# A change to a kernel

A Trainium2 kernel in raw Bass. Each change is traced through the code before it is run; then its result is given, and at the end why.

## The kernel

This version passes the check below. Parts that the changes do not touch are left out, as marked.

~~~python
from contextlib import ExitStack
import numpy as np
import concourse.bass as bass
from concourse import mybir
F32 = mybir.dt.float32
ALU = mybir.AluOpType
ACT = mybir.ActivationFunctionType
AX = mybir.AxisListType.X
T = 128
C = 128
LN_EPS = 1e-5
class Steps:
# ... lines 13 to 15 left out
        self.orders = [[(name, lane) for group in groups for lane in ls for name in group.split()] for ls in lanes]
# ... lines 17 to 20 left out
        for sem in self.sems:
            eng.sem_inc(sem, self.per_trip)
    def did(self, name, lane):
        n = lane % len(self.sems)
        order = self.orders[n]
        assert order[self.next[n]] == (name, lane), (order[self.next[n]], name, lane)
        self.next[n] = (self.next[n] + 1) % self.per_trip
        return self.sems[n], 1
    def at(self, name, trip, lane, ago=0):
        n = lane % len(self.sems)
        place = self.orders[n].index((name, lane)) + 1
        return self.sems[n], trip * self.per_trip + (self.per_trip * (1 - ago) + place)
class Batch:
    def __init__(self, base, trip=None, turn=2):
        self.base, self.trip, self.turn, self.lane, self.slot = base, trip, turn, base % 2, base % 4
# ... lines 36 to 44 left out
class Stage:
    def __init__(self, sem, names):
        self.sem, self.names, self.next = sem, names.split(), 0
    def start(self, eng):
        eng.sem_inc(self.sem, 2 * len(self.names))
    def did(self, name):
        assert self.names[self.next] == name, (self.names[self.next], name)
        self.next = (self.next + 1) % len(self.names)
        return self.sem, 1
    def at(self, name, b, ago=0):
        per = len(self.names)
        return self.sem, b.times(per, (2 - ago) * per + self.names.index(name) + 1)
# ... lines 57 to 78 left out
    def sem(self, name):
        self.sems.append(self.nc.alloc_semaphore(f"{self.prefix}_{name}"))
        return self.sems[-1]
# ... lines 82 to 87 left out
def diagonal(buf, blocks, step, width, rows=128):
    whole = buf[:]
    return bass.AP(tensor=whole.tensor, offset=whole.offset,
                   ap=[[whole.ap[0][0], rows], [step, blocks], [1, width]])
def constants(nc, g, block_scope):
    m = Memory(nc, block_scope, "k")
    g.ident = m.sb("ident", [128, 128])
    g.tri = m.sb("tri", [128, 128])
    g.after = m.sb("after", [128, 128])
# ... lines 97 to 101 left out
    with nc.Block() as block:
# ... lines 103 to 107 left out
        def _(pool):
            for i, (buf, value) in enumerate([(g.ident, 0.0), (g.shift, 0.0), (g.tri, 1.0), (g.after, 1.0),
# ... lines 110 to 112 left out
            pool.affine_select(out=g.ident[:], in_=g.ident[:], compare_op=ALU.not_equal, fill=1.0,
# ... lines 114 to 126 left out
def both(m, name, shape):
    return [m.sb(f"{name}{lane}", shape) for lane in (0, 1)]
def row_statistics(v, vec, trip, l, stats, mv, carrier, src):
    v.bn_stats(stats, src).then_inc(*vec.did("stats", l))
# ... lines 131 to 137 left out
def linear_attention(nc, g):
    H, HD, M, R = 16, 8, 32, 2
    GROUPS, HALVES = 4, 2
    d = g.d
    with ExitStack() as stack:
# ... lines 143 to 168 left out
        loaded, zeroed, prep = m.sem("loaded"), m.sem("zeroed"), m.sem("prep")
# ... lines 170 to 189 left out
        NLOAD, NZERO = 16 * (4 + R + 8 + H), 5
        two = lambda ap: ap.rearrange("p a c -> p (a c)")
        many = lambda ap: ap.rearrange("p i h a t -> p (i h a t)")
        with nc.Block() as block:
            @block.sync
            def _(sp):
# ... lines 196 to 201 left out
                for p in range(4):
                    r = p % 2
                    rows = slice(32 * p, 32 * p + 32)
                    sp.dma_start(node[rows, :], row_bc(d["L0_attn_quad_nodes"][r:r + 1], 32)).then_inc(loaded, 16)
                    sp.dma_start(fweight[rows, 0:1], row_bc(d["L0_attn_quad_weights"][r:r + 1], 32)).then_inc(loaded, 16)
# ... lines 207 to 210 left out
                def step(at):
                    b = at(NORM)
                    if b:
                        src = flat(g.x[:, bass.ds(b.index if b.trip is None else sp.snap(b.index), 1), :])
                        sp.wait_ge(*pool_norm.at("xb", b, ago=2))
                        sp.dma_start(xin[b.lane][:], src).then_inc(x_in[b.lane], 16)
                pipeline(sp, g.NB, LAST + 1, step)
            @block.gpsimd
            def _(gp):
# ... lines 220 to 224 left out
                gp.wait_ge(zeroed, NZERO)
# ... lines 226 to 231 left out
                gp.wait_ge(zeroed, NZERO + 2)
# ... lines 233 to 306 left out
            def _(te):
# ... lines 308 to 311 left out
                te.wait_ge(zeroed, NZERO + 2)
                def scores(b, u):
                    for i2 in (0, 1):
                        for half in range(HALVES):
                            for a in (0, 1):
                                rows = slice(64 * a, 64 * a + 64)
                                mm = te.matmul(score[:, a, 2 * i2 + half], ef[b.lane][rows, 2 * u + i2, half, 1],
                                               ef[b.lane][rows, 2 * u + i2, half, 0], start=True, stop=True)
                    mm.then_inc(*pe_score.did(f"s{u}"))
                def step(at):
                    b = at(FEAT)
                    if b:
# ... lines 324 to 326 left out
                        for a in (0, 1):
                            mm = te.transpose(turned[:, a], qkv[b.lane][:, C * a:C * a + C], g.ident[:])
                        mm.then_inc(*pe_feat.did("qkT"))
                    b = at(LAST)
                    if b:
                        te.wait_ge(*act_out.at("oT", b))
                        for i in range(GROUPS):
                            mm = te.transpose(front[:, T * i:T * i + T], oT[b.lane][:, i], g.ident[:])
# ... lines 335 to 341 left out
                    if b:
# ... lines 343 to 348 left out
                        for half in range(HALVES):
                            for i in range(GROUPS):
                                rows = slice(32 * i, 32 * i + 32)
                                mm = te.matmul(feat[:, i, 2 * T * half:2 * T * half + 2 * T],
                                               omega[rows, half].rearrange("p a r m -> p (a r m)"),
                                               two(qkT[b.lane][rows]), start=True, stop=True)
                        mm.then_inc(*pe_feat.did("f"))
                    b = at(LAST)
                    if b:
                        te.wait_ge(*vec_out.at("att", b))
                        te.transpose(turned[:, 2], att[b.lane][:], g.ident[:]).then_inc(*pe_last.did("attT"))
# ... lines 360 to 370 left out
                    if b:
# ... lines 372 to 375 left out
                        for i in range(GROUPS):
                            for j in range(4):
                                rows = slice(32 * j, 32 * j + 32)
                                mm = te.matmul(feat[rows, 0, T * i:T * i + T], vpad[b.lane][:, 4 * i + j],
# ... lines 380 to 387 left out
                    if b:
# ... lines 389 to 391 left out
                        te.transpose(feat[:, 3, 0:T], xn[b.lane][:], g.ident[:]).then_inc(*pe_norm.did("xnT"))
# ... lines 393 to 492 left out
                pipeline(v, g.NB, LAST + 1, step)
def cross_attention(nc, g):
    H, HD, CD, S = 16, 64, g.d["ctx_512"].shape[2], g.d["ctx_512"].shape[1]
    PAIRS = H // 2
    HB = 6
    d = g.d
    with ExitStack() as stack:
        m = Memory(nc, stack, "ca")
        wqk = m.sb("wqk", [C, PAIRS, 2, CD])
        wvo = m.sb("wvo", [2 * CD, PAIRS, C])
        with ExitStack() as once:
            mo = Memory(nc, once, "cw")
            wq = mo.sb("wq", [C, H * HD])
            wk = mo.sb("wk", [CD, H * HD])
            wv = mo.sb("wv", [CD, H * HD])
            wo = mo.sb("wo", [2 * HD, PAIRS, C])
            wqT = mo.sb("wqT", [2 * HD, PAIRS, C])
            wkT = mo.sb("wkT", [2 * HD, PAIRS, CD])
            wvT = mo.sb("wvT", [2 * HD, PAIRS, CD])
            pw = mo.ps("pw", [128, 4, 512])
            pp = mo.ps("pp", [128, 4, 512])
            loaded, turned, copied, product = (mo.sem(n) for n in ("loaded", "turned", "copied", "product"))
            done = mo.sem("done")
            with nc.Block() as block:
                @block.sync
                def _(sp):
                    sp.dma_start(wq[:], d["L0_xattn_Wq"]).then_inc(loaded, 16)
                    sp.dma_start(wk[:], d["L0_xattn_Wk"]).then_inc(loaded, 16)
                    sp.dma_start(wv[:], d["L0_xattn_Wv"]).then_inc(loaded, 16)
                    sp.dma_start(wo[:], d["L0_xattn_Wo"].rearrange("(j p) n -> p j n", p=128)).then_inc(loaded, 16)
                @block.tensor
                def _(te):
                    te.wait_ge(loaded, 64)
                    for j in range(PAIRS):
                        mm = te.transpose(pw[:, j // 4, C * (j % 4):C * (j % 4) + C], wq[:, 128 * j:128 * j + 128],
                                          g.ident[:])
                    mm.then_inc(turned, 1)
                    for i, w in enumerate((wk, wv)):
                        for j in range(PAIRS):
                            mm = te.transpose(pw[:, 2 + i, CD * j:CD * j + CD], w[:, 128 * j:128 * j + 128],
                                              g.ident[0:CD, 0:CD])
                        mm.then_inc(turned, 1)
                    te.wait_ge(copied, 3)
                    for h in range(H):
                        rows = slice(64 * (h % 2), 64 * (h % 2) + 64)
                        mm = te.matmul(pp[:, h % 2, CD * (h // 2):CD * (h // 2) + CD], wqT[rows, h // 2],
                                       wkT[rows, h // 2], start=True, stop=True)
                    mm.then_inc(product, 1)
                    for h in range(H):
                        rows = slice(64 * (h % 2), 64 * (h % 2) + 64)
                        j = h // 2
                        if h == PAIRS:
                            te.wait_ge(done, 1)
                        bank = 2 + h % 2 if h < PAIRS else h % 2
                        mm = te.matmul(pp[rows, bank, C * (j % 4):C * (j % 4) + C],
                                       wvT[rows, j], wo[rows, j], start=True, stop=True)
                    mm.then_inc(product, 1)
                @block.vector
                def _(v):
                    v.wait_ge(turned, 1)
                    v.tensor_copy(wqT[:].rearrange("p j c -> p (j c)"), pw[:, 0:2].rearrange("p a c -> p (a c)")
                                  ).then_inc(copied, 1)
                    for i, w in enumerate((wkT, wvT)):
                        v.wait_ge(turned, 2 + i)
                        v.tensor_copy(w[:].rearrange("p j c -> p (j c)"), pw[:, 2 + i, 0:PAIRS * CD]
                                      ).then_inc(copied, 1)
                    v.wait_ge(product, 1)
                    v.tensor_scalar(wqk[:].rearrange("p j a c -> p a j c"),
                                    pp[:, 0:2, 0:PAIRS * CD].rearrange("p a (j c) -> p a j c", c=CD),
                                    HD ** -0.5, None, ALU.mult).then_inc(done, 1)
                    v.wait_ge(product, 2)
                    for a in (0, 1):
                        rows = slice(64 * a, 64 * a + 64)
                        for half in (0, 1):
                            bank = 2 + a if half == 0 else a
                            v.tensor_copy(wvo[rows, 4 * half:4 * half + 4],
                                          pp[rows, bank, 0:4 * C].rearrange("p (j c) -> p j c", c=C)
                                          ).then_inc(done, 1)
        bo = m.sb("bo", [T, C])
        eps = m.sb("eps", [128, 1])
# ... lines 573 to 579 stand in the diff
        probT = [m.sb(f"probT{l}", [S, 2, 2, 4, T]) for l in (0, 1)]
        oT = both(m, "oT", [2 * CD, PAIRS, T])
        go_ps = m.ps("go_ps", [128, PAIRS, T])
        turn_ps = m.ps("turn_ps", [128, 2, 4, T])
        score_ps = m.ps("score_ps", [128, 3, 512])
        y_ps = m.ps("y_ps", [128, 512])
        loaded, zeroed = m.sem("loaded"), m.sem("zeroed")
        t_in, c_in = m.lanes("t_in"), m.lanes("c_in")
        vec_norm = Stage(m.sem("vec_norm"), "stats mv xn")
        vec_soft = Stage(m.sem("vec_soft"), "max0 max1 sub0 sub1")
        vec_sum = Stage(m.sem("vec_sum"), "sum rsum")
        vec_out = Stage(m.sem("vec_out"), "x")
        act_norm = Stage(m.sem("act_norm"), "lnv rstd")
        act_turn = Stage(m.sem("act_turn"), "xnT")
        act_key = Stage(m.sem("act_key"), "gT")
        act_soft = Stage(m.sem("act_soft"), "exp")
        act_prob = Stage(m.sem("act_prob"), "pT0 pT1")
        act_out = Stage(m.sem("act_out"), "oT")
        pe_turn = Stage(m.sem("pe_turn"), "xnT")
        pe_key = Stage(m.sem("pe_key"), "g s")
        pe_prob = Stage(m.sem("pe_prob"), "pT0 pT1")
        pe_out = Stage(m.sem("pe_out"), "o y")
# ... lines 602 to 609 stand in the diff
        tail_ps = score_ps[:, 2, 0:(H - 2 * HB) * S].rearrange("p (h s) -> p h s", s=S)
        with nc.Block() as block:
            @block.sync
            def _(sp):
                sp.dma_start(bo[:], row_bc(d["L0_xattn_bo"])).then_inc(loaded, 16)
                sp.wait_ge(zeroed, NZERO)
                def step(at):
                    b = at(TURN)
                    if b:
# ... lines 619 to 626 stand in the diff
                        src = d["ctx_512"][bass.ds(index, 1)].rearrange("b s c -> (b s) c")
                        sp.wait_ge(*pe_out.at("o", b, ago=2))
                        sp.dma_start(ctx[b.lane][:], src).then_inc(c_in[b.lane], 16)
# ... lines 630 to 637 stand in the diff
                gp.wait_ge(loaded, 16)
                def step(at):
                    b = at(SUMS)
                    if b:
                        gp.wait_ge(*vec_sum.at("rsum", b))
                        gp.tensor_tensor(prob[b.slot][:], prob[b.slot][:],
                                         sm[b.lane][:, 1].unsqueeze(2).to_broadcast([T, H, S]), ALU.mult
                                         ).then_inc(*pool_prob.did("norm"))
                    b = at(NORM)
                    if b:
                        gp.wait_ge(*vec_norm.at("xn", b))
                        gp.tensor_tensor(one(b), one(b), bo[:], ALU.add).then_inc(*pool_norm.did("xb"))
                pipeline(gp, g.NB, OUT + 1, step, turn=4)
            @block.scalar
            def _(sc):
                sc.preload_act_table_set("natural_log_exp_and_others")
                for stage in (act_norm, act_turn, act_key, act_soft, act_prob, act_out):
                    stage.start(sc)
                sc.wait_ge(zeroed, NZERO)
                def heads(b, u):
                    sc.wait_ge(*pe_prob.at(f"pT{u}", b))
                    sc.activation(probT[b.lane][:, u].rearrange("s a j t -> s (a j t)"),
                                  turn_ps[0:S].rearrange("s a j t -> s (a j t)"), ACT.Copy
                                  ).then_inc(*act_prob.did(f"pT{u}"))
                def step(at):
                    b = at(OUT)
                    if b:
                        sc.wait_ge(*pe_out.at("o", b))
                        sc.activation(oT[b.lane][:].rearrange("p j t -> p (j t)"), go_ps[:].rearrange("p j t -> p (j t)"),
                                      ACT.Copy).then_inc(*act_out.did("oT"))
                    b = at(PROB)
                    if b:
                        sc.wait_ge(*pe_out.at("o", b, ago=2))
                        heads(b, 0)
                    b = at(TURN)
                    if b:
                        sc.wait_ge(*pe_turn.at("xnT", b))
                        sc.activation(xnT[b.lane][:], y_ps[:, C:C + T], ACT.Copy).then_inc(*act_turn.did("xnT"))
                    b = at(KEY)
                    if b:
                        sc.wait_ge(*pe_key.at("g", b))
                        sc.activation(gT[b.lane][:].rearrange("p j t -> p (j t)"), go_ps[:].rearrange("p j t -> p (j t)"),
                                      ACT.Copy).then_inc(*act_key.did("gT"))
                    b = at(PROB)
                    if b:
                        heads(b, 1)
                    b = at(SOFT)
                    if b:
                        sc.wait_ge(*vec_soft.at("sub1", b))
                        sc.activation(prob[b.slot][:], prob[b.slot][:], ACT.Exp).then_inc(*act_soft.did("exp"))
                    b = at(NORM)
                    if b:
                        l = b.lane
                        sc.wait_ge(*vec_norm.at("mv", b))
                        sc.activation(rstd[l][:, 0:1], mv[l][:, 1:2], ACT.Ln, bias=eps[:]).then_inc(*act_norm.did("lnv"))
                        sc.wait_ge(*act_norm.at("lnv", b))
                        sc.activation(rstd[l][:, 1:2], rstd[l][:, 0:1], ACT.Exp, scale=-0.5).then_inc(*act_norm.did("rstd"))
                pipeline(sc, g.NB, OUT + 1, step, turn=4)
            @block.tensor
            def _(te):
                for stage in (pe_turn, pe_key, pe_prob, pe_out):
                    stage.start(te)
                te.wait_ge(zeroed, NZERO)
# ... lines 701 to 707 stand in the diff
                    if b:
                        te.wait_ge(c_in[b.lane], b.loaded())
                        te.wait_ge(*act_prob.at("pT1", b))
                        if at(KEY + 1):
                            te.wait_ge(*act_key.at("gT", at(KEY + 1)))
                        for u in (0, 1):
                            for a in (0, 1):
                                mm = te.matmul(go_ps[CD * a:CD * a + CD, 4 * u:4 * u + 4].rearrange("p j t -> p (j t)"),
                                               ctx[b.lane][:], probT[b.lane][:, u, a].rearrange("s j t -> s (j t)"),
                                               start=True, stop=True)
                        mm.then_inc(*pe_out.did("o"))
                    b = at(PROB)
                    if b:
                        te.wait_ge(*pool_prob.at("norm", b))
                        te.wait_ge(*act_prob.at("pT1", b, ago=1))
                        heads(b, 0)
                    b = at(TURN)
                    if b:
                        te.wait_ge(*vec_norm.at("xn", b))
                        if at(OUT + 1):
                            te.wait_ge(*vec_out.at("x", at(OUT + 1)))
                        te.transpose(y_ps[:, C:C + T], xn[b.lane][:], g.ident[:]).then_inc(*pe_turn.did("xnT"))
                    b = at(KEY)
                    if b:
                        te.wait_ge(*act_turn.at("xnT", b))
                        if at(OUT):
                            te.wait_ge(*act_out.at("oT", at(OUT)))
                        for j in range(PAIRS):
                            mm = te.matmul(go_ps[:, j], wqk[:, j].rearrange("p a c -> p (a c)"), xnT[b.lane][:],
                                           start=True, stop=True)
                        mm.then_inc(*pe_key.did("g"))
                    b = at(PROB)
                    if b:
                        te.wait_ge(*act_prob.at("pT0", b))
                        heads(b, 1)
                    b = at(OUT)
                    if b:
                        te.wait_ge(*act_out.at("oT", b))
                        if at(TURN):
                            te.wait_ge(*act_turn.at("xnT", at(TURN)))
                        elif at(OUT + 1):
                            te.wait_ge(*vec_out.at("x", at(OUT + 1)))
                        for j in range(PAIRS):
                            mm = te.matmul(y_ps[:, 0:C], oT[b.lane][:, j], wvo[:, j], start=(j == 0), stop=(j == PAIRS - 1))
                        mm.then_inc(*pe_out.did("y"))
                    b = at(KEY)
                    if b:
                        te.wait_ge(t_in[b.lane], b.loaded(32))
# ... lines 756 to 764 stand in the diff
            def _(v):
                for stage in (vec_norm, vec_soft, vec_sum, vec_out):
                    stage.start(v)
                v.wait_ge(zeroed, NZERO)
                def step(at):
                    b = at(SOFT)
                    if b:
                        l = b.lane
                        two = lambda ap: ap[:, 0:2 * HB].rearrange("p (a h) -> p a h", a=2)
                        v.wait_ge(*pe_key.at("s", b))
                        v.tensor_reduce(two(mx[l]), wide_ps, AX, ALU.max).then_inc(*vec_soft.did("max0"))
                        v.tensor_reduce(mx[l][:, 2 * HB:H], tail_ps, AX, ALU.max).then_inc(*vec_soft.did("max1"))
                        v.wait_ge(*vec_soft.at("max0", b))
                        v.tensor_tensor(wide(prob[b.slot]), wide_ps,
                                        two(mx[l]).unsqueeze(3).to_broadcast([T, 2, HB, S]), ALU.subtract
                                        ).then_inc(*vec_soft.did("sub0"))
                        v.wait_ge(*vec_soft.at("max1", b))
                        v.tensor_tensor(tail(prob[b.slot]), tail_ps,
                                        mx[l][:, 2 * HB:H].unsqueeze(2).to_broadcast([T, H - 2 * HB, S]), ALU.subtract
                                        ).then_inc(*vec_soft.did("sub1"))
                    b = at(SUMS)
                    if b:
                        l = b.lane
                        v.wait_ge(*act_soft.at("exp", b))
                        v.wait_ge(*pool_prob.at("norm", b, ago=2))
                        v.tensor_reduce(sm[l][:, 0], prob[b.slot][:], AX, ALU.add).then_inc(*vec_sum.did("sum"))
                        v.wait_ge(*vec_sum.at("sum", b))
                        v.reciprocal(sm[l][:, 1], sm[l][:, 0]).then_inc(*vec_sum.did("rsum"))
                    b = at(NORM)
                    if b:
                        l = b.lane
                        v.bn_stats(stats[l][:], one(b)).then_inc(*vec_norm.did("stats"))
                        v.wait_ge(*vec_norm.at("stats", b))
                        v.memset(rstd[l][:, 1:2], 0.0)
                        v.bn_aggr(mv[l][:], stats[l][:]).then_inc(*vec_norm.did("mv"))
                    b = at(OUT)
                    if b:
                        v.wait_ge(*pe_out.at("y", b))
                        v.wait_ge(*pool_norm.at("xb", b))
                        v.tensor_tensor(one(b), one(b), y_ps[:, 0:C], ALU.add).then_inc(*vec_out.did("x"))
                    b = at(NORM)
                    if b:
                        l = b.lane
                        v.wait_ge(*act_norm.at("rstd", b))
                        v.wait_ge(*pe_turn.at("xnT", b, ago=2))
                        v.tensor_scalar(xn[l][:], one(b), mv[l][:, 0:1], rstd[l][:, 1:2], ALU.subtract, ALU.mult
                                        ).then_inc(*vec_norm.did("xn"))
                pipeline(v, g.NB, OUT + 1, step, turn=4)
QK_SCALE = 8.0
ROT_DIM = 64
def shape_tables():
    window, half = 64, np.arange(0, ROT_DIM, 2, dtype=np.float32)
    t = np.arange(T, dtype=np.float32)
    freqs = t[:, None] * (np.float32(1.0) / np.float32(10000.0) ** (half / ROT_DIM))[None, :]
    base = (half + 0.4 * ROT_DIM) / (1.4 * ROT_DIM)
    scale = base[None, :] ** ((t - T // 2) / float(window // 2))[:, None]
    rot = np.zeros((T, 2, 2, ROT_DIM), np.float32)
    for side, s in enumerate((scale * QK_SCALE, 1.0 / scale)):
        rot[:, side, 0] = np.concatenate([np.cos(freqs) * s] * 2, axis=-1)
        rot[:, side, 1] = np.concatenate([-np.sin(freqs) * s, np.sin(freqs) * s], axis=-1)
    return {"rot": rot}
def laid_out(inputs):
    return {"ctx_T": np.ascontiguousarray(np.swapaxes(np.asarray(inputs["ctx_512"]), 1, 2))}
def local_attention(nc, g, layer):
    H, HD = 8, ROT_DIM
    PAIRS, INNER, HALF = H // 2, H * HD, C // 2
    d = g.d
    first = layer == 0
    with ExitStack() as stack:
        m = Memory(nc, stack, f"l{layer}")
        wqkv = m.sb("wqkv", [C, 3, INNER])
        wo = m.sb("wo", [2 * HD, PAIRS, C])
        rot = m.sb("rot", [T, 2, 2, HD])
        qks = m.sb("qks", [T, 2, 2, HD])
        eps, lnscale = m.sb("eps", [128, 1]), m.sb("lnscale", [128, 1])
        stats, mv, rstd = both(m, "stats", [T, 6]), both(m, "mv", [T, 2]), both(m, "rstd", [T, 2])
        stats0, mv0, rstd0 = both(m, "stats0", [T, 6]), both(m, "mv0", [T, 2]), both(m, "rstd0", [T, 2])
        h, h2, hT = both(m, "h", [T, C]), both(m, "h2", [T, C]), both(m, "hT", [C, T])
        sq, rc, rs = (both(m, n, [T, 2, H, HD]) for n in ("sq", "rc", "rs"))
        ss = both(m, "ss", [T, 3, 2 * H])
        val = [m.sb(f"val{i}", [T, H, HD + 1]) for i in range(4)]
        qT, kT = both(m, "qT", [2 * HD, PAIRS, T]), both(m, "kT", [2 * HD, PAIRS, T])
        prob, probT = both(m, "prob", [T, 2, PAIRS, T]), both(m, "probT", [T, 2, PAIRS, T])
# ... lines 848 to 851 left out
        turn_ps = m.ps("turn_ps", [128, 2, PAIRS, T])
        score_ps = m.ps("score_ps", [128, 2, PAIRS, T])
        loaded, zeroed, prep = m.sem("loaded"), m.sem("zeroed"), m.sem("prep")
# ... lines 855 to 874 left out
        NZERO, NLOAD = 6, 16 * 9
        one = lambda ap, b: flat(ap[:, bass.ds(b.index, 1), :])
        wide = lambda ap: ap.rearrange("p a j t -> p (a j t)")
        with nc.Block() as block:
            @block.sync
            def _(sp):
# ... lines 881 to 888 left out
                sp.wait_ge(zeroed, NZERO)
# ... lines 890 to 940 left out
            def _(sc):
# ... lines 942 to 944 left out
                sc.wait_ge(zeroed, NZERO + 4)
                def step(at):
                    b = at(ATT)
                    if b:
                        sc.wait_ge(*pe_att.at("pv", b, ago=2))
                        for a in (0, 1):
                            sc.wait_ge(*pe_att.at(f"pT{a}", b))
                            sc.activation(probT[b.lane][:, a].rearrange("p j t -> p (j t)"),
                                          turn_ps[:, a].rearrange("p j t -> p (j t)"), ACT.Copy).then_inc(*act_att.did(f"pT{a}"))
# ... lines 954 to 960 left out
                    if b:
                        for a, (name, buf) in enumerate((("qT", qT), ("kT", kT))):
                            sc.wait_ge(*pe_score.at(name, b))
                            sc.activation(buf[b.lane][:].rearrange("p j t -> p (j t)"),
                                          turn_ps[:, a].rearrange("p j t -> p (j t)"), ACT.Copy).then_inc(*act_turn.did(name))
                    b = at(QKV)
                    if b:
                        sc.wait_ge(*pe_qkv.at("hT", b))
                        sc.activation(hT[b.lane][:], turn_ps[:, 0, 0], ACT.Copy).then_inc(*act_qkv.did("hT"))
                    b = at(ATT)
                    if b:
                        sc.wait_ge(*pe_att.at("attT", b))
                        sc.activation(attT[b.lane][:].rearrange("p j t -> p (j t)"),
                                      turn_ps[:, 1].rearrange("p j t -> p (j t)"), ACT.Copy).then_inc(*act_att.did("attT"))
                    b = at(SOFT)
                    if b:
                        l = b.lane
                        sc.wait_ge(*vec_max.at("max", b))
                        for a in (0, 1):
                            for j in range(PAIRS):
                                ex = sc.activation(prob[l][:, a, j], prob[l][:, a, j], ACT.Exp, bias=mx[l][:, a, j:j + 1])
                        ex.then_inc(*act_exp.did("exp"))
                    b = at(QKV)
                    if b:
                        sc.wait_ge(*pe_qkv.at("v", b))
                        sc.activation(val[b.slot][:, :, 0:HD], pv_ps[:, 0].rearrange("p (h e) -> p h e", e=HD), ACT.Copy
# ... lines 987 to 1011 left out
            def _(te):
# ... lines 1013 to 1015 left out
                te.wait_ge(zeroed, NZERO + 4)
                def step(at):
                    b = at(ATT)
                    if b:
# ... lines 1020 to 1024 left out
                        for a in (0, 1):
                            for j in range(PAIRS):
                                mm = te.transpose(turn_ps[:, a, j], prob[l][:, a, j], g.ident[:])
                            mm.then_inc(*pe_att.did(f"pT{a}"))
                        for a in (0, 1):
# ... lines 1030 to 1032 left out
                            for j in range(PAIRS):
                                mm = te.matmul(pv_ps[:, a, (HD + 1) * j:(HD + 1) * j + HD + 1], probT[l][:, a, j],
                                               val[b.slot][:, 2 * j + a], start=True, stop=True)
                        mm.then_inc(*pe_att.did("pv"))
                    b = at(SCORE)
                    if b:
# ... lines 1039 to 1042 left out
                        for a, name in enumerate(("qT", "kT")):
                            for j in range(PAIRS):
                                mm = te.transpose(turn_ps[:, a, j], rc[l][:, a, 2 * j:2 * j + 2].rearrange("p h e -> p (h e)"),
                                                  g.ident[:])
                            mm.then_inc(*pe_score.did(name))
                    b = at(QKV)
                    if b:
# ... lines 1050 to 1053 left out
                        te.transpose(turn_ps[:, 0, 0], h[l][:], g.ident[:]).then_inc(*pe_qkv.did("hT"))
                    b = at(ATT)
                    if b:
# ... lines 1057 to 1059 left out
                        for j in range(PAIRS):
                            mm = te.transpose(turn_ps[:, 1, j], att[b.lane][:, 128 * j:128 * j + 128], g.ident[:])
                        mm.then_inc(*pe_att.did("attT"))
                    b = at(SCORE)
                    if b:
# ... lines 1065 to 1067 left out
                        for j in range(PAIRS):
                            for a in (0, 1):
                                rows = slice(HD * a, HD * a + HD)
                                mm = te.matmul(score_ps[:, a, j], qT[l][rows, j], kT[l][rows, j], start=True, stop=True)
# ... lines 1072 to 1093 left out
            def _(v):
# ... lines 1095 to 1099 left out
                def step(at):
                    b = at(SOFT)
                    if b:
# ... lines 1103 to 1105 left out
                        v.tensor_tensor(prob[l][:].rearrange("p a j t -> p (a j) t"),
                                        score_ps[:].rearrange("p a j t -> p (a j) t"),
# ... lines 1108 to 1114 left out
                    if b:
                        l = b.lane
                        v.wait_ge(*vec_max.at("mask", b))
                        v.tensor_reduce(mx[l][:], prob[l][:], AX, ALU.max, negate=True
# ... lines 1119 to 1150 left out
                    if b:
                        l = b.lane
                        tab = lambda trig, part: rot[:, :, trig, part].unsqueeze(2).to_broadcast([T, 2, H, part.stop - part.start])
                        lo, hi, whole = slice(0, HD // 2), slice(HD // 2, HD), slice(0, HD)
# ... lines 1155 to 1173 left out
def gated_mlp(nc, g, layer):
    HID = g.d["L0_ffn_w2"].shape[1]
    CH = -(-HID // 128)
# ... lines 1177 to 1181 left out
    with ExitStack() as stack:
# ... lines 1183 to 1192 left out
        loaded, zeroed = m.sem("loaded"), m.sem("zeroed")
# ... lines 1194 to 1197 left out
        NZERO, NLOAD = 5, 16 * (6 + 2 * CH)
        with nc.Block() as block:
            @block.sync
            def _(sp):
                sp.wait_ge(zeroed, NZERO)
# ... lines 1203 to 1214 left out
                with sp.Fori(0, TRIPS) as trip:
                    for l in (0, 1):
                        b = sp.snap(trip * 4 + 2 * l)
                        src = g.hn[:, bass.ds(b, 2), :]
                        sp.wait_ge(*pe.at("hT", trip, l, ago=1))
                        sp.dma_start(hin[l][:], src).then_inc(h_in[l], 16)
# ... lines 1221 to 1227 left out
            def _(sc):
                act.start(sc)
                sc.wait_ge(zeroed, NZERO)
# ... lines 1231 to 1238 left out
            def _(te):
                pe.start(te)
                te.wait_ge(loaded, NLOAD)
                te.wait_ge(zeroed, NZERO)
                with te.Fori(0, TRIPS) as trip:
                    for l in (0, 1):
                        te.wait_ge(h_in[l], trip * 16 + 16)
                        te.wait_ge(*vec.at("y", trip, l, ago=1))
                        for i in (0, 1):
                            mm = te.transpose(ps[l][:, 3, T * i:T * i + T], hin[l][:, i], g.ident[:])
# ... lines 1249 to 1264 left out
            def _(v):
                vec.start(v)
                v.wait_ge(loaded, NLOAD)
                v.wait_ge(zeroed, NZERO)
# ... lines 1269 to 1297 left out
def mamba(nc, g):
    DIRS, TAPS, NH, HD, DS = 2, 4, 4, 64, 128
    DI = NH * HD
    PAIRS = DI // 128
# ... lines 1302 to 1307 left out
    with ExitStack() as stack:
# ... lines 1309 to 1320 left out
        with ExitStack() as once:
# ... lines 1322 to 1332 left out
            with nc.Block() as block:
                @block.sync
                def _(sp):
# ... lines 1336 to 1339 left out
                    for k, n in enumerate(names):
# ... lines 1341 to 1350 left out
                        heads = slice(NH * k, NH * k + NH)
# ... lines 1352 to 1374 left out
                def _(v):
# ... lines 1376 to 1381 left out
                    for h in range(HEADS):
                        v.tensor_scalar(ddiag[:, h], g.ident[:], dcol[:, h:h + 1], None, ALU.mult).then_inc(kept, 1)
                    bank = lambda b: pw[:, b].rearrange("p (a c) -> p a c", c=128)
                    v.wait_ge(turned, 1)
                    for k in range(DIRS):
                        for j in range(TAPS):
                            src = bank(4 * k + j)
                            v.tensor_scalar(wx[:, k, j].rearrange("p (a c) -> p a c", c=128), src[:, 0:2], nw[:, 0:1],
                                            None, ALU.mult).then_inc(kept, 1)
                            v.tensor_scalar(wbc[:, k, j], src[:, 2:4], nw[:, 0:1], None, ALU.mult).then_inc(kept, 1)
# ... lines 1392 to 1402 left out
                def _(te):
                    KEPT = HEADS + 2 * DIRS * TAPS
                    te.wait_ge(tap, DIRS * 4 * TAPS)
                    for k in range(DIRS):
                        for j in range(TAPS):
                            for a in range(4):
                                mm = te.transpose(pw[:, 4 * k + j, 128 * a:128 * a + 128], tapped[:, k, a, j], g.ident[:])
                    mm.then_inc(turned, 1)
                    te.wait_ge(kept, KEPT)
                    for k in range(DIRS):
                        for a in range(PAIRS):
                            te.transpose(pw[:, 0, 128 * (2 * k + a):128 * (2 * k + a) + 128], win[:, k, a], g.ident[:])
                        te.transpose(pw[:, 1, NH * k:NH * k + NH], wind[:, k], g.ident[0:NH, 0:NH])
                        mm = te.transpose(pw[:, 2, C * k:C * k + C], proj[:, k], g.ident[:])
# ... lines 1417 to 1439 left out
        zeroed = m.sem("zeroed")
# ... lines 1441 to 1452 left out
        with nc.Block() as block:
            @block.sync
            def _(sp):
                with sp.Fori(0, TRIPS) as trip:
                    for l in (0, 1):
                        src = flat(g.x[:, bass.ds(sp.snap(trip * 2 + l), 1), :])
                        sp.wait_ge(*vec.at("xb", trip, l, ago=1))
                        sp.dma_start(xin[l][:], src).then_inc(x_in[l], 16)
# ... lines 1461 to 1529 left out
            def _(te):
# ... lines 1531 to 1534 left out
                def turn(trip):
                    for l in (0, 1):
                        te.wait_ge(*vec_ahead.at("xn", trip, l))
                        te.transpose(ps[l][:, 1, 0:T], xn[l][:], g.ident[:]).then_inc(*pe_ahead.did("xT", l))
                def mix(trip, more):
# ... lines 1540 to 1572 left out
                    for l in (0, 1):
                        te.wait_ge(*act.at("sz", trip, l))
                        te.wait_ge(*vec.at("m", trip, l))
                        for h in range(HEADS):
                            rows = slice(64 * (h % 2), 64 * (h % 2) + 64)
                            mm = te.matmul(ps[l][rows, 2, T * (h // 2):T * (h // 2) + T],
# ... lines 1579 to 1692 left out
def context_attention(nc, g):
    H, HD, CD, S = 16, 8, g.d["ctx_512"].shape[2], g.d["ctx_512"].shape[1]
    GROUPS = 4
    SCALE = float(HD) ** -0.5
    d = g.d
    with ExitStack() as stack:
        m = Memory(nc, stack, "xa")
        wq, wk, wv, wo = m.sb("wq", [C, C]), m.sb("wk", [CD, C]), m.sb("wv", [CD, C]), m.sb("wo", [C, C])
# ... lines 1701 to 1706 left out
        ctxT, kT = both(m, "ctxT", [CD, S]), both(m, "kT", [C, S])
        kblock = both(m, "kblock", [C, 4, S])
        vpad = [m.sb(f"vpad{i}", [128, H, 32]) for i in range(4)]
        prob, probT = both(m, "prob", [T, H, S]), both(m, "probT", [128, H, T])
# ... lines 1711 to 1713 left out
        score_ps = m.ps("score_ps", [128, GROUPS, 512])
# ... lines 1715 to 1717 left out
        loaded, zeroed, prep, scaled, made = (m.sem(n) for n in ("loaded", "zeroed", "prep", "scaled", "made"))
# ... lines 1719 to 1730 left out
        pe_key = Stage(m.sem("pe_key"), "qkv s")
# ... lines 1732 to 1736 left out
        NZERO, NLOAD = 6, 8 * 16
        one = lambda b: flat(g.x[:, bass.ds(b.index, 1), :])
        with nc.Block() as block:
            @block.sync
            def _(sp):
                for buf, src in ((wq, d["L1_xattn_Wq"]), (wk, d["L1_xattn_Wk"]), (wv, d["L1_xattn_Wv"]),
# ... lines 1743 to 1745 left out
                    sp.dma_start(buf[:], src).then_inc(loaded, 16)
                def step(at):
                    b = at(TURN)
                    if b:
                        index = b.index if b.trip is None else sp.snap(b.index)
                        src = d["ctx_T"][bass.ds(index, 1)].rearrange("b c s -> (b c) s")
                        sp.wait_ge(*pe_key.at("qkv", b, ago=2))
                        sp.dma_start(ctxT[b.lane][:], src).then_inc(c_in[b.lane], 16)
                pipeline(sp, g.NB, OUT + 2, step, turn=4)
            @block.gpsimd
            def _(gp):
# ... lines 1757 to 1760 left out
                gp.wait_ge(zeroed, NZERO)
# ... lines 1762 to 1772 left out
                def step(at):
                    b = at(KEY)
                    if b:
                        l = b.lane
                        gp.wait_ge(*act_key.at("kT", b))
                        gp.wait_ge(*pe_key.at("s", b, ago=2))
                        gp.tensor_tensor(kblock[l][:], kT[l][:].unsqueeze(1).to_broadcast([C, 4, S]),
                                         gmask[:].unsqueeze(2).to_broadcast([C, 4, S]), ALU.mult).then_inc(*pool_key.did("kb"))
# ... lines 1781 to 1786 left out
            def _(sc):
# ... lines 1788 to 1790 left out
                sc.wait_ge(zeroed, NZERO + 4)
# ... lines 1792 to 1794 left out
                def heads(b, u):
                    sc.wait_ge(*pe_prob.at(f"pT{u}", b))
                    sc.activation(probT[b.lane][0:S, 8 * u:8 * u + 8].rearrange("p h t -> p (h t)"),
                                  prob_ps[0:S].rearrange("p h t -> p (h t)"), ACT.Copy).then_inc(*act_prob.did(f"pT{u}"))
                def step(at):
# ... lines 1800 to 1809 left out
                    if b:
                        l = b.lane
                        sc.wait_ge(*pe_key.at("qkv", b))
                        sc.activation(qT[l][:], qkv_ps[:, 0:T], ACT.Identity, bias=bq[:, 0:1], scale=SCALE
                                      ).then_inc(*act_key.did("qT"))
                        sc.activation(kT[l][:], qkv_ps[:, T:T + S], ACT.Identity, bias=bk[:, 0:1]
# ... lines 1816 to 1824 left out
                    if b:
                        sc.wait_ge(*vec_soft.at("sub", b))
                        sc.activation(prob[b.lane][:], prob[b.lane][:], ACT.Exp).then_inc(*act_soft.did("exp"))
# ... lines 1828 to 1836 left out
            def _(te):
                for stage in (pe_turn, pe_key, pe_prob, pe_out):
                    stage.start(te)
                te.wait_ge(zeroed, NZERO + 4)
                te.wait_ge(loaded, NLOAD)
                def heads(b, u):
                    for h in range(8):
                        mm = te.transpose(prob_ps[0:S, h], prob[b.lane][:, 8 * u + h], g.ident[:])
                    mm.then_inc(*pe_prob.did(f"pT{u}"))
                def step(at):
                    b = at(OUT)
                    if b:
# ... lines 1849 to 1852 left out
                        for i in range(GROUPS):
                            for j in range(4):
                                mm = te.matmul(out_ps[32 * j:32 * j + 32, T * i:T * i + T], vpad[b.slot][0:S, 4 * i + j],
                                               probT[l][0:S, 4 * i + j], start=True, stop=True)
# ... lines 1857 to 1863 left out
                    if b:
# ... lines 1865 to 1872 left out
                        te.matmul(qkv_ps[:, T:T + S], wk[:], ctxT[l][:], start=True, stop=True)
                        te.matmul(qkv_ps[0:S, 2 * T:2 * T + C], ctxT[l][:], wv[:], start=True, stop=True
                                  ).then_inc(*pe_key.did("qkv"))
                    b = at(OUT)
                    if b:
# ... lines 1878 to 1880 left out
                        for i in range(GROUPS):
                            mm = te.transpose(score_ps[:, 0, T * i:T * i + T], oT[b.lane][:, i], g.ident[:])
# ... lines 1883 to 1888 left out
                    if b:
                        te.wait_ge(*vec_out.at("att", b))
                        te.transpose(out_ps[:, 0:T], att[b.lane][:], g.ident[:]).then_inc(*pe_out.did("attT"))
                    b = at(KEY)
                    if b:
# ... lines 1894 to 1897 left out
                        for i in range(GROUPS):
                            rows = slice(32 * i, 32 * i + 32)
                            mm = te.matmul(score_ps[:, i, 0:4 * S], qT[l][rows], kblock[l][rows].rearrange("p h s -> p (h s)"),
                                           start=True, stop=True)
                        mm.then_inc(*pe_key.did("s"))
# ... lines 1903 to 1909 left out
                    if b:
# ... lines 1911 to 1913 left out
                        te.transpose(qkv_ps[:, 3 * T:4 * T], xn[b.lane][:], g.ident[:]).then_inc(*pe_turn.did("xnT"))
                pipeline(te, g.NB, OUT + 2, step, turn=4)
            @block.vector
            def _(v):
# ... lines 1918 to 1920 left out
                v.wait_ge(zeroed, NZERO + 4)
                v.wait_ge(prep, 2)
                v.tensor_reduce(gmask[:], hmask[:].rearrange("p (i h) -> p h i", h=4), AX, ALU.add).then_inc(made, 1)
                def step(at):
                    b = at(SOFT)
                    if b:
                        l = b.lane
                        scores = score_ps[:, :, 0:4 * S].rearrange("p a (h s) -> p a h s", s=S)
                        four = lambda ap: ap.rearrange("p (a h) -> p a h", a=4)
                        v.wait_ge(*pe_key.at("s", b))
# ... lines 1931 to 1939 left out
                    if b:
# ... lines 1941 to 1943 left out
                        v.tensor_tensor(prob[l][:].rearrange("p (a h) s -> p a h s", a=4), scores,
                                        four(mx[l][:]).unsqueeze(3).to_broadcast([T, 4, 4, S]), ALU.subtract
# ... lines 1946 to 1954 left out
                    if b:
                        v.wait_ge(*pe_key.at("qkv", b))
                        v.wait_ge(*act_key.at("kT", b))
                        v.tensor_tensor(vpad[b.slot][0:S, :, 0:HD], qkv_ps[0:S, 2 * T:2 * T + C].rearrange("p (h e) -> p h e", e=HD),
                                        bv[0:S].rearrange("p (h e) -> p h e", e=HD), ALU.add).then_inc(*vec_key.did("v"))
                    b = at(OUT)
                    if b:
                        l = b.lane
                        pvT = score_ps[:, 0].rearrange("p (h e) -> p h e", e=32)
# ... lines 1964 to 1981 left out
def experts(nc, g):
    E, HID, K = 16, 64, 2
    N = E * HID
    CH = N // 128
    LOW, HIGH = -3.0e38, 3.0e38
    d = g.d
    with ExitStack() as stack:
# ... lines 1989 to 2006 left out
        turn_ps = m.ps("turn_ps", [128, CH, T])
        gate_ps = m.ps("gate_ps", [128, 512])
        y_ps = m.ps("y_ps", [128, 512])
        loaded, zeroed = m.sem("loaded"), m.sem("zeroed")
# ... lines 2011 to 2016 left out
        act_out = Stage(m.sem("act_out"), "gT hT0 hT1")
        pe_turn = Stage(m.sem("pe_turn"), "xnT")
        pe_route = Stage(m.sem("pe_route"), "r h")
        pe_out = Stage(m.sem("pe_out"), "gT hT0 hT1 y")
# ... lines 2021 to 2023 left out
        NZERO, NLOAD = 5, 6 * 16
        one = lambda b: flat(g.x[:, bass.ds(b.index, 1), :])
        with nc.Block() as block:
# ... lines 2027 to 2055 left out
            def _(sc):
# ... lines 2057 to 2059 left out
                sc.wait_ge(zeroed, NZERO)
                def step(at):
# ... lines 2062 to 2069 left out
                    if b:
                        l = b.lane
                        sc.wait_ge(*pe_out.at("gT", b))
                        sc.activation(gateT[l][:], gate_ps[0:E, 0:T], ACT.Copy).then_inc(*act_out.did("gT"))
                        for u in (0, 1):
                            sc.wait_ge(*pe_out.at(f"hT{u}", b))
                            sc.activation(hidT[l][:, 4 * u:4 * u + 4].rearrange("p j t -> p (j t)"),
                                          turn_ps[:, 4 * u:4 * u + 4].rearrange("p j t -> p (j t)"), ACT.Relu
# ... lines 2078 to 2084 left out
            def _(te):
# ... lines 2086 to 2088 left out
                def step(at):
                    b = at(OUT)
                    if b:
# ... lines 2092 to 2094 left out
                        te.transpose(gate_ps[0:E, 0:T], gate[l][:], g.ident[:]).then_inc(*pe_out.did("gT"))
                    b = at(TURN)
                    if b:
                        te.wait_ge(*vec_norm.at("xn", b))
                        te.wait_ge(*act_turn.at("xnT", b, ago=1))
                        te.transpose(xn_ps[:, 0:T], xn[b.lane][:], g.ident[:]).then_inc(*pe_turn.did("xnT"))
# ... lines 2101 to 2112 left out
                    if b:
                        l = b.lane
                        te.wait_ge(*pool_hid.at("hid", b))
                        for u in (0, 1):
                            for j in range(4 * u, 4 * u + 4):
                                mm = te.transpose(turn_ps[:, j], hid[l][:, 2 * j:2 * j + 2].rearrange("p e h -> p (e h)"),
                                                  g.ident[:])
                            mm.then_inc(*pe_out.did(f"hT{u}"))
                        te.wait_ge(*act_out.at("gT", b))
# ... lines 2122 to 2130 left out
            def _(v):
# ... lines 2132 to 2134 left out
                v.wait_ge(zeroed, NZERO)
                def step(at):
# ... lines 2137 to 2170 left out
                    if b:
                        l = b.lane
                        v.wait_ge(*vec_route.at("left", b))
                        v.wait_ge(*pe_out.at("gT", b, ago=2))
# ... lines 2175 to 2218 left out
~~~

## The check

Each version is built for the chip and then run in the instruction-level simulator with its race detector on. The run must end, and the outputs must be finite and agree with the reference within bounds. A version can fail by a data race, a semaphore race, a deadlock, NaN or inf, wrong values, a read of memory that it has not written, or a refusal by the build. The simulator fills memory that was never written with NaN and refuses most reads of bytes that still belong to an earlier tile.

## Change 1, to the kernel above

~~~diff
--- before.py
+++ after.py
@@ -573,7 +573,7 @@
         stats, mv, rstd = both(m, "stats", [T, 6]), both(m, "mv", [T, 2]), both(m, "rstd", [T, 2])
         xn, xnT = both(m, "xn", [T, C]), both(m, "xnT", [C, T])
         ctx = both(m, "ctx", [S, CD])
-        ctxT = both(m, "ctxT", [2 * CD, 2, S])
+        ctxT = both(m, "ctxT", [2 * CD, S])
         gT = both(m, "gT", [2 * CD, PAIRS, T])
         prob = [m.sb(f"prob{i}", [T, H, S]) for i in range(4)]
         mx, sm = both(m, "mx", [T, H]), both(m, "sm", [T, 2, H])
@@ -602,8 +602,9 @@
         pool_norm = Stage(m.sem("pool_norm"), "xb")
         pool_prob = Stage(m.sem("pool_prob"), "norm")
         NORM, TURN, KEY, SOFT, SUMS, PROB, OUT = range(7)
-        NZERO = 3
+        NZERO = 1
         one = lambda b: flat(g.x[:, bass.ds(b.index, 1), :])
+        place = lambda a, j: HB * a + j if j < HB else 2 * HB + 2 * a + j - HB
         wide = lambda buf: buf[:, 0:2 * HB].rearrange("p (a h) s -> p a h s", a=2)
         tail = lambda buf: buf[:, 2 * HB:H]
         wide_ps = score_ps[:, 0:2, 0:HB * S].rearrange("p a (h s) -> p a h s", s=S)
@@ -619,8 +620,8 @@
                         index = b.index if b.trip is None else sp.snap(b.index)
                         src = d["ctx_T"][bass.ds(index, 1)].rearrange("b c s -> (b c) s")
                         sp.wait_ge(*pe_key.at("s", b, ago=2))
-                        sp.dma_start(ctxT[b.lane][0:CD, 0], src).then_inc(t_in[b.lane], 16)
-                        sp.dma_start(ctxT[b.lane][CD:2 * CD, 1], src).then_inc(t_in[b.lane], 16)
+                        sp.dma_start(ctxT[b.lane][0:CD], src).then_inc(t_in[b.lane], 16)
+                        sp.dma_start(ctxT[b.lane][CD:2 * CD], src).then_inc(t_in[b.lane], 16)
                     b = at(SUMS)
                     if b:
                         index = b.index if b.trip is None else sp.snap(b.index)
@@ -630,8 +631,6 @@
                 pipeline(sp, g.NB, OUT + 1, step, turn=4)
             @block.gpsimd
             def _(gp):
-                for l in (0, 1):
-                    gp.memset(ctxT[l][:], 0.0).then_inc(zeroed, 1)
                 gp.memset(eps[:], LN_EPS).then_inc(zeroed, 1)
                 pool_norm.start(gp)
                 pool_prob.start(gp)
@@ -701,7 +700,7 @@
                 def heads(b, u):
                     for a in (0, 1):
                         for j in range(4):
-                            mm = te.transpose(turn_ps[0:S, a, j], prob[b.slot][:, 2 * (4 * u + j) + a], g.ident[:])
+                            mm = te.transpose(turn_ps[0:S, a, j], prob[b.slot][:, place(a, 4 * u + j)], g.ident[:])
                     mm.then_inc(*pe_prob.did(f"pT{u}"))
                 def step(at):
                     b = at(OUT)
@@ -756,9 +755,11 @@
                         te.wait_ge(*act_key.at("gT", b))
                         if at(SOFT):
                             te.wait_ge(*vec_soft.at("sub1", at(SOFT)))
-                        for j in range(PAIRS):
-                            mm = te.matmul(score_ps[:, j // 3, 2 * S * (j % 3):2 * S * (j % 3) + 2 * S], gT[b.lane][:, j],
-                                           ctxT[b.lane][:].rearrange("p a s -> p (a s)"), start=True, stop=True)
+                        for i in range(PAIRS):
+                            for a, j in ((0, i), (1, (i + HB) % PAIRS)):
+                                rows, q = slice(CD * a, CD * a + CD), place(a, j)
+                                mm = te.matmul(score_ps[:, q // HB, S * (q % HB):S * (q % HB) + S], gT[b.lane][rows, j],
+                                               ctxT[b.lane][rows], start=True, stop=True)
                         mm.then_inc(*pe_key.did("s"))
                 pipeline(te, g.NB, OUT + 1, step, turn=4)
             @block.vector
~~~

### Trace

1. The hunks in order.
   - ctxT goes from [2*CD, 2, S] to [2*CD, S], two lanes.
   - NZERO goes from 3 to 1, and the lambda `place(a, j)` is added.
   - The two `sp` loads of ctxT now address rows 0:CD and CD:2*CD without a middle index.
   - The two ctxT memsets on `gp`, each an increment of `zeroed`, are gone.
   - `heads` on `te` reads prob at `place(a, 4*u + j)` instead of `2*(4*u+j)+a`.
   - The score group turns from 8 matmuls of K=2*CD and N=2*S into 16 of K=CD and N=S. It writes the three banks of score_ps.

2. Sizes. `wvo` is [2*CD, PAIRS, C] and is filled through `rows = slice(64*a, 64*a+64)`. `pw[:, 2+i, 0:PAIRS*CD]` must fit 512 columns. Both agree with CD = 64. S comes from an input not printed. `0:HB*S` inside a 512-column bank gives S <= 85, and the same bound held before. ctxT shrinks, so space is no question. PSUM stays 2+2+3+1 = 8 banks.

3. ctxT loads. Is every byte the matmuls read written first? Destination [0:64] is [64, S] and [64:128] is [64, S], each from the [64, S] source. The two cover all 128 rows. Each adds 16, and `te.wait_ge(t_in[b.lane], b.loaded(32))` asks for 32 per use of the lane. Nothing relies on the zero half any more, because no matmul crosses the two row halves. Reuse of the lane is held by `sp.wait_ge(*pe_key.at("s", b, ago=2))`. For the first batch that value is (2-2)*2+1+1 = 2, and the start adds 2*2 = 4, so it passes at once. For batch 2 it is 6, which is batch 0's "s". The load waits for the last reader.

4. `zeroed`. The remaining increment in this function is `gp.memset(eps[:], LN_EPS).then_inc(zeroed, 1)`. NZERO = 1 matches it exactly; before it was 2+1 = 3. Waiters are sp, sc, te and v. The only data behind it is eps, read by `ACT.Ln, bias=eps[:]` after sc's wait. The removed memsets carried no other wait, and their write-after-write against the DMA is gone with them. A wait for 1 can be met by one increment only.

5. `place` by hand, HB = 6.
   - a=0: j=0..5 gives q=0..5, and j=6,7 gives 12,13.
   - a=1: j=0..5 gives 6..11, and j=6,7 gives 14,15.
   
   All 16 values occur once. Bank q//6 and slot q%6: q=0..5 bank 0, q=6..11 bank 1, q=12..15 bank 2 slots 0..3.

6. Do the readers agree with that layout? `wide_ps` is banks 0 and 1 with six slots each, and `wide(prob)` is prob[:, 0:12] as (a h), so bank*6+slot = q. `tail_ps` is bank 2 with 4*S columns, and `tail(prob)` is prob[:, 12:16]. prob[q] therefore holds head (a, j) with q = place(a, j). Max, sum, exp and normalisation work per q and need no head order. `heads` picks place(a, 4u+j) into turn_ps[a, j]. With u=1, j=3, a=1 it reads place(1,7) = 15, and the score of pair 7, half 1 went to bank 2 slot 3, which is 15. probT then has the old meaning [u, a, j], and the `go_ps[CD*a:...]` products are unchanged.

7. Arithmetic. Rows 64a..64a+63 of gT[:, j] hold wqk's (a c) part for head 2j+a. Contracting them with ctx^T on the same rows gives the score that formerly needed the zero block.

8. Operand rules. lhsT is [64, 128] and rhs is [64, S], both starting at partition 0 or both at 64. Output is 128 partitions by S fp32 columns in one bank, last end 6*S <= 510. K = 64 tiles at rows 64 already run in `pp[:, h % 2, ...]`. Every matmul has start=True and no sum spans two matmuls, so clearing the bank's written bits loses nothing.

9. Do two row tiles meet in one bank? The Trainium skill's PSUM page says different row tiles may not write one bank at the same time, and that software must keep them apart. The issue order is:
   - i=0: (0,0) bank 0; (1,6) q14 bank 2
   - i=1: (0,1) bank 0; (1,7) q15 bank 2
   - i=2: (0,2) bank 0; (1,0) bank 1
   - i=3,4,5: bank 0; bank 1
   - i=6: (0,6) q12 bank 2; (1,4) bank 1
   - i=7: (0,7) q13 bank 2; (1,5) bank 1
   
   Neighbours never share a bank. Bank 2 is written by tile 64 at i=0,1 and by tile 0 at i=6,7.

10. Can i=1's write still be in flight at i=6? No semaphore stands between them. The skill's TensorE page states that matmuls start and end in program order, while different row tiles overlap. Tile 64 must stream four more matmuls (i=2..5) behind q15, and tile 0 must stream i=2..5 before q12. Four streams of S columns each, with S about 77, make some 300 array cycles against a drain of about 128. q12 also starts no earlier than i=5's tile-64 matmul, so q15 has finished. A checker that insists on a semaphore between row tiles in one bank would still object; nothing printed decides that.

11. Completion and neighbours. `mm` at the end is (1, 5), and its increment stands for all 16 because matmuls complete in program order. v reads after `pe_key.at("s", b)`. The next group waits for `vec_soft.at("sub1", at(SOFT))`, whose SOFT batch is the previous one, and sub1 follows sub0 on VectorE, so all three banks have been read. Matmuls before the group write y_ps and those after it write go_ps or turn_ps, which are other banks. The `at(KEY)` wait for gT is unchanged.

12. Weighing. Layout, counts and values close. The riskiest access is bank 2 of score_ps, shared by row tiles 0 and 64. The line that closes it is `for a, j in ((0, i), (1, (i + HB) % PAIRS))`, which puts eight matmuls between the last write of one tile there and the first of the other. The forecast is a pass, with a PSUM bank conflict as the only serious alternative.

Verdict before the run: it passes the check (chance of passing: 77 in 100).

### Result

The version failed with a data race.

~~~text
PsumBankConflict: PSUM bank conflict (core 0): PE WRITE(ca_score_ps) and the earlier PE WRITE(ca_score_ps) both use PSUM bank 6, partitions 0-31, and nothing orders them: the earlier instruction is PE instruction #3270 and engine PE is only synchronized with PE instructions through #3266. PSUM collision: two Tensor Engine matmuls from different row tiles (stationary operands at SBUF partitions 64 and 0, tiling mode 64x128) write the same PSUM bank quadrant (partitions 0-127 and 0-127) without ordering. The PE array runs different row tiles of one tiling mode concurrently; on trn2 this is NRT error 1004 (PSUM_COLLISION) at 4 or more fp32 columns per matmul and silently wrong sums at 1-2 columns.
Prior Instruction I-2227 :  PE Matmult out=[dt.float32@ca_score_ps_set+1255:[[1536, 128], [1, 77]]] in=[dt.float32@ca_ctxT0_set+4928:[[77, 64], [1, 77]], dt.float32@ca_gT0_set+66432:[[1024, 64], [1, 128]]] start_tensor_calc=True stop_tensor_calc=True tile_size=(64, 128) tile_position=(64, 0) 
Current Instruction I-2236 :  PE Matmult out=[dt.float32@ca_score_ps_set+1024:[[1536, 128], [1, 77]]] in=[dt.float32@ca_ctxT0_set:[[77, 64], [1, 77]], dt.float32@ca_gT0_set+768:[[1024, 64], [1, 128]]] start_tensor_calc=True stop_tensor_calc=True tile_size=(64, 128) tile_position=(0, 0) 
~~~

## Trying a fix

Steps 9 and 10 found this pair. I-2227 is q15: offset 1255 = 2*512 + 3*77, row tile 64. I-2236 is q12: offset 1024, row tile 0. PE's synchronization reaches only #3266, short of #3270. q12 needs a wait on q15's completion; all eight banks are taken.

~~~diff
--- before.py
+++ after.py
@@ -597,5 +597,5 @@
         act_out = Stage(m.sem("act_out"), "oT")
         pe_turn = Stage(m.sem("pe_turn"), "xnT")
-        pe_key = Stage(m.sem("pe_key"), "g s")
+        pe_key = Stage(m.sem("pe_key"), "g s1 s")
         pe_prob = Stage(m.sem("pe_prob"), "pT0 pT1")
         pe_out = Stage(m.sem("pe_out"), "o y")
@@ -757,8 +757,12 @@
                             te.wait_ge(*vec_soft.at("sub1", at(SOFT)))
                         for i in range(PAIRS):
+                            if i == HB:
+                                te.wait_ge(*pe_key.at("s1", b))
                             for a, j in ((0, i), (1, (i + HB) % PAIRS)):
                                 rows, q = slice(CD * a, CD * a + CD), place(a, j)
                                 mm = te.matmul(score_ps[:, q // HB, S * (q % HB):S * (q % HB) + S], gT[b.lane][rows, j],
                                                ctxT[b.lane][rows], start=True, stop=True)
+                            if i == PAIRS - HB - 1:
+                                mm.then_inc(*pe_key.did("s1"))
                         mm.then_inc(*pe_key.did("s"))
                 pipeline(te, g.NB, OUT + 1, step, turn=4)
~~~

The increment sits on q15 at i=1, the wait before q12 at i=6, so tile 64 has left bank 2 before tile 0 enters; banks 0 and 1 each keep one row tile. The stage now counts three per batch and starts at six; every printed waiter uses `at`, so its values follow. The increment precedes its wait on the same queue, so no deadlock arises. The remaining risk is another conflict that this one hid. Chance of passing: 90 in 100.

The patched version passed the check.

The run confirms that the wait on the (1, 7) matmul before the (0, 6) matmul satisfies the check, and that no second fault was hidden behind the first; nothing was run on a chip. The patch cures the fault: the increment sits on q15 itself. It gives up only the freedom of q12 and the matmuls behind it to start before q15 completes, and keeps the smaller ctxT and all 16 half-height matmuls.

## Why change 1 failed

The rule comes from the Trainium skill's PSUM page: different row tiles may not write one PSUM bank at the same time, and software must synchronise them. Before the change each score matmul contracted all 128 rows of ctxT, so the group had no row tiles to keep apart.

Chip harm is unclear: a true overlap raises error 1004 or gives wrong sums, but whether writes eight matmuls apart overlap was not run.

The trace in hindsight. Steps 9 and 10 found the pair and the missing semaphore. Step 10 then closed the point with "so q15 has finished". That rests on an estimate of stream lengths against the drain, and such spacing is not a form of synchronisation.

Step 10's "nothing printed decides that" is literally fair, since the check does not say how its race detector treats row tiles. It was still no ground for closing the point: step 9 had itself cited that software must keep the row tiles apart. The message shows that the detector asks for an ordering, and the patched version passed once it had one.

The setup code also showed the care needed: `bank = 2 + h % 2 if h < PAIRS else h % 2` keeps each row tile in its own banks. The wait on `done` there serves another purpose: it holds the reuse of banks 0 and 1 until VectorE has read them. `place` keeps that for banks 0 and 1 and drops it for bank 2.

Step 12 names the loop order as the closing line; it only puts distance between the writes. The layout of step 5 and the counts of steps 3 and 4 hold.

To carry over. When a full-height matmul is split into row tiles, list the tiles that write each PSUM bank. Where two tiles of one tiling mode write the same 32-partition quadrant of one bank, require that a wait or an explicit drain orders the later write after the earlier tile's matmul, directly or through another engine's wait as `sub1` does between batches, and do not accept issue distance in its place.
